# A change to a kernel

A Trainium2 kernel in raw Bass. Each change is traced through the code before it is run; then its result is given, and at the end why.

## The inputs

From the reference program:

~~~python
kernel_name = 'mk_adj_preln_d1_adj_r2_330335'
_drawn_inputs = setup_inputs
def setup_inputs(seed: int=0):
    np.random.seed(seed)
    _w = jnp.asarray
    def _rec_inputs():
        import jax
        import jax.numpy as jnp
        _gk = jax.random.key(seed)
        x = -0.003407 + 1.001 * jax.random.normal(jax.random.fold_in(_gk, 1), (64, 128, 128), jnp.float32)
        _a = jax.random.bernoulli(jax.random.fold_in(_gk, 2), 0.015625, (64, 128, 128))
        _a = jnp.logical_or(_a, jnp.swapaxes(_a, -1, -2))
        _a = jnp.logical_or(_a, jnp.eye(128, dtype=bool))
        _af = _a.astype(jnp.float32)
        _af = _af * jax.random.uniform(jax.random.fold_in(_gk, 3), (64, 128, 128), jnp.float32, 0.05, 1)
        adj = _af
        return (x, adj)
    x, adj = _rec_inputs()
    def _L0_gnn_setup():
        import jax, jax.numpy as jnp
        import numpy as np
        B, S, H, HID = (1, 512, 128, 128)
        LN_EPS = 1e-05
        def _layernorm(y, gamma, beta):
            mu = jnp.mean(y, axis=-1, keepdims=True)
            var = jnp.mean(jnp.square(y - mu), axis=-1, keepdims=True)
            return (y - mu) * jax.lax.rsqrt(var + LN_EPS) * gamma + beta
        key = jax.random.key(seed)
        ks = jax.random.split(key, 8)
        x = jax.random.normal(ks[0], (B, S, H), dtype=jnp.float32)
        adj = jax.random.uniform(ks[1], (B, S, S), dtype=jnp.float32)
        W1 = jax.random.normal(ks[2], (2 * H, HID), dtype=jnp.float32) / np.sqrt(2 * H)
        b1 = jnp.zeros((HID,), dtype=jnp.float32)
        W2 = jax.random.normal(ks[3], (HID, HID), dtype=jnp.float32) / np.sqrt(HID)
        b2 = jnp.zeros((HID,), dtype=jnp.float32)
        gamma = jnp.ones((HID,), dtype=jnp.float32)
        beta = jnp.zeros((HID,), dtype=jnp.float32)
        return {'x': x, 'adj': adj, 'W1': W1, 'b1': b1, 'W2': W2, 'b2': b2, 'gamma': gamma, 'beta': beta}
    _L0_gnn_all = _L0_gnn_setup()
    _L0_gnn_in = {k: v for k, v in _L0_gnn_all.items() if k in ('W1', 'b1', 'W2', 'b2', 'gamma', 'beta')}
    del _L0_gnn_all
    return {'x': x, 'adj': adj, 'L0_gnn_W1': _L0_gnn_in['W1'], 'L0_gnn_b1': _L0_gnn_in['b1'], 'L0_gnn_W2': _L0_gnn_in['W2'], 'L0_gnn_b2': _L0_gnn_in['b2'], 'L0_gnn_gamma': _L0_gnn_in['gamma'], 'L0_gnn_beta': _L0_gnn_in['beta']}
def setup_inputs(seed=0):
    import zlib
    import numpy as np
    out = dict(_drawn_inputs(seed))
    spreads = {'L0_gnn_b1': (0.0, 0.1),
     'L0_gnn_b2': (0.0, 0.1),
     'L0_gnn_gamma': (1.0, 0.2),
     'L0_gnn_beta': (0.0, 0.1)}
    factors = {}
    for name, (base, spread) in spreads.items():
        noise = np.random.default_rng([zlib.crc32(name.encode()), seed]).standard_normal(out[name].shape)
        drawn = base * np.exp(spread * noise) if base else spread * noise
        out[name] = jnp.asarray(drawn.astype(out[name].dtype))
    for name, factor in factors.items():
        out[name] = (out[name] * factor).astype(out[name].dtype)
    return out
~~~

## The kernel

This version passes the check below.

~~~python
import concourse.bass as bass
from concourse import mybir
from contextlib import ExitStack
def gnn_layer(nc, x, adj, w1, b1, w2, b2, gamma, beta, out):
    F32, F32R, F16, BF16, I32 = (mybir.dt.float32, mybir.dt.float32r, mybir.dt.float16,
                                 mybir.dt.bfloat16, mybir.dt.int32)
    ALU, ACT, AX = mybir.AluOpType, mybir.ActivationFunctionType, mybir.AxisListType
    BATCHES, NODES, FEAT = x.shape
    P = 128
    CHUNKS = 6
    EDGES = CHUNKS * P
    HALF = EDGES // 2
    WINDOWS = -(-NODES * NODES // EDGES)
    GB = 4
    GROUPS = BATCHES // GB
    BODY = 2 * GB
    HEAD = 2 * GB
    LOOPED = BATCHES - HEAD - BODY
    EPS = 1e-05
    assert NODES == P and FEAT == P and LOOPED % BODY == 0
    x_d = x.rearrange("b n f -> n b f")
    adj_d = adj.rearrange("b n m -> n b m")
    out_d = out.rearrange("b n f -> n b f")
    ctx = ExitStack()
    with ctx:
        def sb(name, shape, dt=F32):
            return ctx.enter_context(nc.sbuf_tensor(name, shape, dt))
        def pb(name, shape, dt=F32):
            return ctx.enter_context(nc.psum_tensor(name, shape, dt))
        def sem(name):
            return ctx.enter_context(nc.semaphore(name))
        ident = sb("ident", [P, P])
        before = sb("before", [P, P], BF16)
        upto = sb("upto", [P, P], BF16)
        minus_half = sb("minus_half", [P, CHUNKS])
        eps_x = sb("eps_x", [P, GB])
        eps_z = sb("eps_z", [P, CHUNKS])
        tri = sb("tri", [P, P])
        ones = sb("ones", [P, P], BF16)
        ones_f = sb("ones_f", [P, P])
        position_f = sb("position_f", [P, EDGES])
        position = sb("position", [P, EDGES], F16)
        number = sb("number", [P, EDGES], F16)
        number_col = sb("number_col", [P, CHUNKS])
        restart = sb("restart", [P, GB * P], BF16)
        w1_sb = sb("w1_sb", [P, 2 * P])
        b1_col = sb("b1_col", [P, 1])
        w2_in = sb("w2_in", [P, P])
        w2_c = sb("w2_c", [P, P])
        b2_all = sb("b2_all", [P, P])
        b2_c = sb("b2_c", [P, P])
        b2_part = sb("b2_part", [P, 3, P], BF16)
        b2_rest = sb("b2_rest", [P, 2, P])
        b2_rows = sb("b2_rows", [P, 3, P], BF16)
        b2_k = sb("b2_k", [P, P], BF16)
        mean_w = sb("mean_w", [P, 2])
        gamma_all = sb("gamma_all", [P, P])
        gamma_s = sb("gamma_s", [P, P])
        beta_all = sb("beta_all", [P, P])
        window = sb("window", [P, 1])
        most = sb("most", [P, GB])
        most_1 = sb("most_1", [P, 1])
        most_i = sb("most_i", [P, 1], I32)
        x_g = [sb(f"x_g{i}", [P, GB, P]) for i in range(2)]
        adj_g = [sb(f"adj_g{i}", [P, GB, P]) for i in range(2)]
        res_g = [sb(f"res_g{i}", [P, GB, P]) for i in range(2)]
        out_g = [sb(f"out_g{i}", [P, GB, P]) for i in range(2)]
        edge_g = [sb(f"edge_g{i}", [P, GB * P], BF16) for i in range(2)]
        rank_g = [sb(f"rank_g{i}", [P, GB * P]) for i in range(2)]
        count_g = sb("count_g", [P, GB], BF16)
        bound_g = [sb(f"bound_g{i}", [P, 2 * GB]) for i in range(2)]
        stats_g = sb("stats_g", [P, GB, 6])
        mv_g = [sb(f"mv_g{i}", [P, GB, 2]) for i in range(2)]
        rstd_g = [sb(f"rstd_g{i}", [P, GB]) for i in range(2)]
        degree_g = [sb(f"degree_g{i}", [P, GB]) for i in range(2)]
        r = sb("r", [P, P])
        rT = sb("rT", [P, P])
        numbers = [sb(f"numbers{i}", [P, P], F32R) for i in range(2)]
        past = sb("past", [P, EDGES], F16)
        src_hot = [sb(f"src_hot{i}", [P, EDGES], F32R) for i in range(2)]
        dst_hot = sb("dst_hot", [P, EDGES], F32R)
        proj_hi = [sb(f"proj_hi{i}", [P, 2 * P], F32R) for i in range(2)]
        proj_lo = [sb(f"proj_lo{i}", [P, 2 * P], F32R) for i in range(2)]
        table = [sb(f"table{i}", [P, 4 * P], F32R) for i in range(2)]
        hidden = sb("hidden", [P, EDGES])
        z_sb = [sb(f"z_sb{i}", [P, EDGES]) for i in range(2)]
        square = sb("square", [P, EDGES])
        sumsq = sb("sumsq", [P, CHUNKS])
        rstd = sb("rstd", [P, CHUNKS])
        own = sb("own", [P, EDGES], BF16)
        weight = [sb(f"weight{i}", [P, EDGES]) for i in range(4)]
        scaled = [sb(f"scaled{i}", [P, P]) for i in range(2)]
        xvar = sb("xvar", [P, GB])
        var = sb("var", [P, CHUNKS])
        beta_x = sb("beta_x", [P, P])
        bankA = pb("bankA", [P, 2, 512])
        bankZ = pb("bankZ", [P, 2, 512])
        bankW = pb("bankW", [P, CHUNKS, 2 * P])
        bankH = pb("bankH", [P, 512])
        edges_ps = bankA[:, :, 0:HALF]
        z_ps = bankZ[:, :, 0:HALF]
        out_ps = bankH[:, 0:P]
        bound_ps = bankH[:, 2 * P:2 * P + 2 * GB]
        xT_ps = bankH[:, 0:P]
        proj_ps = bankH[:, 0:2 * P]
        adjT_ps = bankH[:, 2 * P:3 * P]
        numT_ps = bankH[:, 3 * P:4 * P]
        def halves(t):
            return t.rearrange("p (a n) -> p a n", a=2)
        def chunk(t, k):
            return t[:, k * P:(k + 1) * P]
        def z_chunk(k):
            return bankZ[:, k // 3, (k % 3) * P:(k % 3 + 1) * P]
        r_done = sem("r_done")
        xT_done = sem("xT_done")
        rT_done = sem("rT_done")
        hi_done = sem("hi_done")
        lo_done = sem("lo_done")
        numbers_done = sem("numbers_done")
        past_done = sem("past_done")
        src_done = sem("src_done")
        tableT_done = sem("tableT_done")
        table_done = sem("table_done")
        adj_lo_done = sem("adj_lo_done")
        found_done = sem("found_done")
        dst_done = sem("dst_done")
        pre_done = sem("pre_done")
        hidden_done = sem("hidden_done")
        z_done = sem("z_done")
        sumsq_done = sem("sumsq_done")
        z_sb_done = sem("z_sb_done")
        var_done = sem("var_done")
        rstd_done = sem("rstd_done")
        rows_done = sem("rows_done")
        own_done = sem("own_done")
        weight_done = sem("weight_done")
        sum_done = sem("sum_done")
        scaled_done = sem("scaled_done")
        beta_done = sem("beta_done")
        base_done = sem("base_done")
        out_done = sem("out_done")
        edge_done = sem("edge_done")
        rank_done = sem("rank_done")
        count_done = sem("count_done")
        boundmm_done = sem("boundmm_done")
        bound_done = sem("bound_done")
        stats_done = sem("stats_done")
        mean_done = sem("mean_done")
        xvar_done = sem("xvar_done")
        xrstd_done = sem("xrstd_done")
        degree_done = sem("degree_done")
        x_in = [sem(f"x_in{i}") for i in range(2)]
        adj_in = [sem(f"adj_in{i}") for i in range(2)]
        res_in = [sem(f"res_in{i}") for i in range(2)]
        stored = [sem(f"stored{i}") for i in range(2)]
        params_in = sem("params_in")
        pool_set = sem("pool_set")
        const_set = sem("const_set")
        window_set = sem("window_set")
        flag_step = sem("flag_step")
        flag_set = sem("flag_set")
        block = ctx.enter_context(nc.Block())
        def reach(eng, s, value):
            if not isinstance(value, int) or value > 0:
                eng.wait_ge(s, value)
        def sweep(eng, step, done):
            for c in range(-3, HEAD):
                step(0, done, c, lambda b: 0 <= b < BATCHES)
            with eng.Fori(0, LOOPED - BODY + 1, BODY) as m:
                for c in range(HEAD, HEAD + BODY):
                    step(m, m + done, c, lambda b: True)
            for c in range(HEAD + LOOPED, BATCHES + GB):
                step(0, done, c, lambda b: 0 <= b < BATCHES)
        def sweeps(eng, make):
            sweep(eng, make(True), 0)
            if make.__name__ == "vector_steps":
                make.flag()
            eng.wait_ge(flag_set, 1)
            edges = eng.value_load(most_i[P - 1:P, 0:1], min_val=0, max_val=NODES * NODES)
            with eng.If(edges > EDGES):
                with eng.Fori(BATCHES, BATCHES * WINDOWS, BATCHES) as done:
                    if make.__name__ == "vector_steps":
                        make.advance(done)
                    sweep(eng, make(False), done)
        def groups_of(v, g):
            return (v // GB if isinstance(v, int) else v * 1 // GB) + g + 1
        def loads_of(v, g):
            return v * (16 // (2 * GB)) + 16 * (g // 2 + 1)
        @block.sync
        def _(sp):
            sp.dma_start(x_g[0][:, :, :], x_d[:, 0:GB, :]).then_inc(x_in[0], 16)
            sp.dma_start(adj_g[0][:, :, :], adj_d[:, 0:GB, :]).then_inc(adj_in[0], 16)
            for dst, src in ((w1_sb[:, 0:P], w1[0:P, :]), (w1_sb[:, P:2 * P], w1[P:2 * P, :]),
                             (b1_col[:, :], b1.rearrange("(k a) -> k a", a=1)), (w2_in[:, :], w2),
                             (b2_all[:, :], b2.partition_broadcast(P)),
                             (gamma_all[:, :], gamma.partition_broadcast(P)),
                             (beta_all[:, :], beta.partition_broadcast(P))):
                sp.dma_start(dst, src).then_inc(params_in, 16)
            def held(value):
                return value if isinstance(value, int) else sp.snap(value)
            def sync_steps(first):
                def step(m, v, c, live):
                    if c % GB == 3 and live(c - 4):
                        g = (c - 4) // GB
                        at = bass.ds(held(m + GB * g), GB)
                        sp.wait_ge(out_done, v + c - 4 + 1)
                        sp.dma_start(out_d[:, at, :], out_g[g % 2][:, :, :]).then_inc(stored[g % 2], 16)
                    g = c // GB + 1
                    if (c % GB == 0 or c == -3 and not first) and live(GB * g):
                        i = g % 2
                        at = bass.ds(held(m + GB * g), GB)
                        used = held(v + GB * (g - 1))
                        if not first:
                            used_out = held(v + GB * (g - 2) + GB)
                            last_store = held(loads_of(v, g) - 16 * GROUPS // 2)
                        if first:
                            reach(sp, base_done, used)
                        reach(sp, r_done, used)
                        reach(sp, tableT_done, used)
                        sp.dma_start(x_g[i][:, :, :], x_d[:, at, :]).then_inc(x_in[i], 16)
                        sp.dma_start(adj_g[i][:, :, :], adj_d[:, at, :]).then_inc(adj_in[i], 16)
                        if not first:
                            sp.wait_ge(stored[i], last_store)
                            sp.wait_ge(out_done, used_out)
                            sp.dma_start(res_g[i][:, :, :], out_d[:, at, :]).then_inc(res_in[i], 16)
                return step
            def all_stored(windows):
                for i in range(2):
                    sp.wait_ge(stored[i], 16 * (GROUPS // 2) * windows)
            sweep(sp, sync_steps(True), 0)
            all_stored(1)
            sp.wait_ge(flag_set, 1)
            edges = sp.value_load(most_i[P - 1:P, 0:1], min_val=0, max_val=NODES * NODES)
            with sp.If(edges > EDGES):
                with sp.Fori(BATCHES, BATCHES * WINDOWS, BATCHES) as done:
                    sweep(sp, sync_steps(False), done)
                all_stored(WINDOWS)
        @block.gpsimd
        def _(pool):
            pool.iota(position_f[:, :], [[1, EDGES]], base=0, channel_multiplier=0,
                      allow_small_or_imprecise_dtypes=True).then_inc(pool_set, 1)
            pool.iota(number_col[:, :], [[P, CHUNKS]], base=1, channel_multiplier=1,
                      allow_small_or_imprecise_dtypes=True).then_inc(pool_set, 1)
            pool.memset(ones_f[:, :], 1.0).then_inc(pool_set, 1)
            pool.memset(minus_half[:, :], -0.5).then_inc(pool_set, 1)
            pool.memset(eps_x[:, :], EPS).then_inc(pool_set, 1)
            pool.memset(eps_z[:, :], EPS * FEAT).then_inc(pool_set, 1)
            pool.wait_ge(pool_set, 6)
            for dst, op, base in ((ident, ALU.is_equal, 0), (tri, ALU.is_gt, 0)):
                pool.affine_select(out=dst[:, :], in_=ones_f[:, :], compare_op=op, fill=0.0, base=base,
                                   pattern=[[1, P]], channel_multiplier=-1).then_inc(pool_set, 1)
            def pool_steps(first):
                def step(m, v, c, live):
                    b = c
                    if live(b) and first:
                        g, k = b // GB, b % GB
                        pool.wait_ge(degree_done, (m // GB) + g + 1)
                        pool.wait_ge(x_in[g % 2], loads_of(v, g))
                        reach(pool, stored[g % 2], loads_of(v, g - 2))
                        reach(pool, base_done, v + b)
                        pool.tensor_tensor(beta_x[:, :], beta_all[:, :],
                                           degree_g[g % 2][:, k:k + 1].to_broadcast([P, P]),
                                           ALU.mult).then_inc(beta_done, 1)
                        pool.wait_ge(beta_done, v + b + 1)
                        pool.tensor_tensor(out_g[g % 2][:, k, :], x_g[g % 2][:, k, :], beta_x[:, :],
                                           ALU.add).then_inc(base_done, 1)
                    if live(c - 1):
                        b = c - 1
                        pool.wait_ge(sumsq_done, v + b + 1)
                        reach(pool, z_sb_done, v + b)
                        pool.tensor_tensor(var[:, :], sumsq[:, :], eps_z[:, :],
                                           ALU.add).then_inc(var_done, 1)
                        pool.wait_ge(var_done, v + b + 1)
                        pool.tensor_tensor(rstd[:, :], var[:, :], minus_half[:, :],
                                           ALU.pow).then_inc(rstd_done, 1)
                    b = c - 3
                    if live(b):
                        g, k = b // GB, b % GB
                        if first:
                            base = out_g[g % 2]
                            pool.wait_ge(base_done, v + b + 1)
                        else:
                            base = res_g[g % 2]
                            pool.wait_ge(res_in[g % 2], loads_of(v, g) - 16 * GROUPS // 2)
                            pool.wait_ge(stored[g % 2], loads_of(v, g - 2))
                        pool.wait_ge(scaled_done, v + b + 1)
                        pool.tensor_tensor(out_g[g % 2][:, k, :], base[:, k, :], scaled[b % 2][:, :],
                                           ALU.add).then_inc(out_done, 1)
                    if c % GB == 2 and live(c + 2):
                        g = (c + 2) // GB
                        pool.wait_ge(mean_done, groups_of(v, g))
                        reach(pool, xrstd_done, groups_of(v, g - 1))
                        pool.tensor_tensor(xvar[:, :], mv_g[g % 2][:, :, 1], eps_x[:, :],
                                           ALU.add).then_inc(xvar_done, 1)
                        pool.wait_ge(xvar_done, groups_of(v, g))
                        pool.tensor_tensor(rstd_g[g % 2][:, :], xvar[:, :], minus_half[:, 0:GB],
                                           ALU.pow).then_inc(xrstd_done, 1)
                return step
            sweeps(pool, pool_steps)
        @block.scalar
        def _(act):
            act.wait_ge(const_set, 1)
            def scalar_steps(first):
                def step(m, v, c, live):
                    if live(c + 1):
                        b = c + 1
                        act.wait_ge(xT_done, v + b + 1)
                        act.activation(rT[:, :], xT_ps, ACT.Copy).then_inc(rT_done, 1)
                    if live(c - 1):
                        b = c - 1
                        act.wait_ge(z_done, v + b + 1)
                        reach(act, rstd_done, v + b)
                        for k in range(CHUNKS):
                            last = act.activation(chunk(square, k), z_chunk(k), ACT.Square,
                                                  accum_out=sumsq[:, k:k + 1])
                        last.then_inc(sumsq_done, 1)
                    if live(c + 1):
                        b = c + 1
                        g, k = b // GB, b % GB
                        act.wait_ge(tableT_done, v + b + 1)
                        act.wait_ge(xrstd_done, groups_of(v, g))
                        act.activation(proj_hi[b % 2][:, :], proj_ps, ACT.Copy,
                                       scale=rstd_g[g % 2][:, k:k + 1]).then_inc(hi_done, 1)
                        act.activation(table[b % 2][:, 0:2 * P], bankH[:, 2 * P:4 * P], ACT.Copy)\
                           .then_inc(table_done, 1)
                    if live(c):
                        b = c
                        act.wait_ge(pre_done, v + b + 1)
                        act.activation(halves(hidden[:, :]), edges_ps, ACT.Relu, bias=b1_col[:, 0:1])\
                           .then_inc(hidden_done, 1)
                    if live(c - 1):
                        b = c - 1
                        act.wait_ge(rstd_done, v + b + 1)
                        reach(act, sum_done, v + b - 1)
                        for k in range(CHUNKS):
                            last = act.activation(chunk(z_sb[b % 2], k), z_chunk(k), ACT.Copy,
                                                  scale=rstd[:, k:k + 1])
                        last.then_inc(z_sb_done, 1)
                return step
            sweeps(act, scalar_steps)
        @block.vector
        def _(dve):
            made = [0]
            def then(ins):
                made[0] += 1
                ins.then_inc(window_set, 1)
                dve.wait_ge(window_set, made[0])
            then(dve.memset(restart[:, :], 1.0))
            dve.memset(ones[:, :], 1.0)
            dve.memset(window[:, :], 0.0)
            dve.memset(most[:, :], 0.0)
            for t in table:
                dve.memset(t[:, 3 * P:4 * P].bitcast(F32), 0.0)
            then(dve.memset(restart[:, :].rearrange("p (b n) -> p b n", b=GB)[:, :, 0:1], 0.0))
            dve.wait_ge(pool_set, 8)
            dve.tensor_copy(position[:, :], position_f[:, :])
            dve.tensor_scalar(number[:, :], position_f[:, :], 1.0, None, ALU.add)
            dve.tensor_copy(before[:, :], tri[:, :])
            then(dve.tensor_tensor(upto[:, :], tri[:, :], ident[:, :], ALU.add))
            dve.wait_ge(params_in, 16 * 7)
            dve.tensor_reduce(mean_w[:, 0:1], w2_in[:, :], AX.X, ALU.add)
            then(dve.tensor_reduce(mean_w[:, 1:2], b2_all[:, :], AX.X, ALU.add))
            then(dve.tensor_scalar(mean_w[:, :], mean_w[:, :], 1.0 / FEAT, None, ALU.mult))
            dve.tensor_scalar(w2_c[:, :], w2_in[:, :], mean_w[:, 0:1], None, ALU.subtract)
            then(dve.tensor_scalar(b2_c[:, :], b2_all[:, :], mean_w[:, 1:2], None, ALU.subtract))
            then(dve.tensor_copy(b2_part[:, 0, :], b2_c[:, :]))
            then(dve.tensor_tensor(b2_rest[:, 0, :], b2_c[:, :], b2_part[:, 0, :], ALU.subtract))
            then(dve.tensor_copy(b2_part[:, 1, :], b2_rest[:, 0, :]))
            then(dve.tensor_tensor(b2_rest[:, 1, :], b2_rest[:, 0, :], b2_part[:, 1, :], ALU.subtract))
            then(dve.tensor_copy(b2_part[:, 2, :], b2_rest[:, 1, :]))
            for n in range(3):
                last = dve.tensor_scalar(b2_rows[:, n, :], b2_part[:, n, :], ident[:, n:n + 1], None, ALU.mult)
            then(last)
            then(dve.tensor_tensor(b2_rows[:, 0, :], b2_rows[:, 0, :], b2_rows[:, 1, :], ALU.add))
            dve.tensor_tensor(b2_k[:, :], b2_rows[:, 0, :], b2_rows[:, 2, :], ALU.add)
            dve.tensor_scalar(gamma_s[:, :], gamma_all[:, :], float(FEAT) ** 0.5, None, ALU.mult)\
               .then_inc(const_set, 1)
            def vector_steps(first):
                def step(m, v, c, live):
                    if live(c - 3):
                        b = c - 3
                        dve.wait_ge(sum_done, v + b + 1)
                        reach(dve, out_done, v + b - 1)
                        dve.tensor_tensor(scaled[b % 2][:, :], out_ps, gamma_s[:, :],
                                          ALU.mult).then_inc(scaled_done, 1)
                    if c % GB == 3 and live(c + 1):
                        g = (c + 1) // GB
                        i = g % 2
                        dve.wait_ge(boundmm_done, groups_of(v, g))
                        if first:
                            dve.tensor_tensor(most[:, :], bound_ps[:, GB:2 * GB], most[:, :], ALU.max)\
                               .then_inc(flag_step, 1)
                        dve.tensor_scalar(bound_g[i][:, :], bound_ps, window[:, 0:1], None, ALU.subtract)\
                           .then_inc(bound_done, 1)
                    if live(c):
                        b = c
                        dve.wait_ge(found_done, v + b + 1)
                        dve.tensor_tensor(halves(dst_hot[:, :]), edges_ps, halves(number[:, :]),
                                          ALU.is_equal).then_inc(dst_done, 1)
                    if live(c - 1):
                        b = c - 1
                        dve.wait_ge(own_done, v + b + 1)
                        reach(dve, sum_done, v + b - 3)
                        dve.tensor_tensor(weight[b % 4][:, :].rearrange("p (k n) -> p k n", k=CHUNKS),
                                          bankW[:, :, 0:P],
                                          own[:, :].rearrange("p (k n) -> p k n", k=CHUNKS),
                                          ALU.mult).then_inc(weight_done, 1)
                    if live(c + 1):
                        b = c + 1
                        g, k = b // GB, b % GB
                        at = slice(k * P, (k + 1) * P)
                        first_edge = bound_g[g % 2][:, k:k + 1]
                        end_edge = bound_g[g % 2][:, GB + k:GB + k + 1]
                        dve.wait_ge(bound_done, groups_of(v, g))
                        dve.scalar_tensor_tensor(numbers[b % 2][:, :], rank_g[g % 2][:, at], first_edge,
                                                 edge_g[g % 2][:, at], ALU.add, ALU.mult)\
                           .then_inc(numbers_done, 1)
                        dve.tensor_scalar(past[:, :], position[:, :], end_edge, None, ALU.is_ge)\
                           .then_inc(past_done, 1)
                        dve.wait_ge(past_done, v + b + 1)
                        dve.scalar_tensor_tensor(src_hot[b % 2][:, :], position[:, :], first_edge,
                                                 past[:, :], ALU.is_ge, ALU.subtract)\
                           .then_inc(src_done, 1)
                    if c % GB == 1 and live(c + 3):
                        g = (c + 3) // GB
                        i = g % 2
                        dve.wait_ge(adj_in[i], loads_of(v, g))
                        dve.tensor_scalar(edge_g[i][:, :], adj_g[i][:, :, :].rearrange("p b n -> p (b n)"),
                                          0.0, None, ALU.not_equal).then_inc(edge_done, 1)
                        dve.wait_ge(edge_done, groups_of(v, g))
                        dve.tensor_tensor_scan(rank_g[i][:, :], restart[:, :], edge_g[i][:, :], 0.0,
                                               ALU.mult, ALU.add).then_inc(rank_done, 1)
                        dve.wait_ge(rank_done, groups_of(v, g))
                        dve.tensor_copy(count_g[:, :], rank_g[i][:, P - 1:GB * P:P]).then_inc(count_done, 1)
                    if c % GB == 2 and live(c + 2):
                        g = (c + 2) // GB
                        i = g % 2
                        dve.wait_ge(x_in[i], loads_of(v, g))
                        for k in range(GB):
                            last = dve.bn_stats(stats_g[:, k, :], x_g[i][:, k, :])
                        last.then_inc(stats_done, 1)
                        dve.wait_ge(stats_done, groups_of(v, g))
                        for k in range(GB):
                            last = dve.bn_aggr(mv_g[i][:, k, :], stats_g[:, k, :])
                        last.then_inc(mean_done, 1)
                    if c % GB == 3 and live(c + 1) and first:
                        g = (c + 1) // GB
                        dve.tensor_reduce(degree_g[g % 2][:, :], adj_g[g % 2][:, :, :], AX.X, ALU.add)\
                           .then_inc(degree_done, 1)
                    if live(c + 1):
                        b = c + 1
                        g, k = b // GB, b % GB
                        dve.wait_ge(table_done, v + b + 1)
                        dve.scalar_tensor_tensor(proj_lo[b % 2][:, :], proj_ps, rstd_g[g % 2][:, k:k + 1],
                                                 proj_hi[b % 2][:, :].bitcast(F32), ALU.mult, ALU.subtract)\
                           .then_inc(lo_done, 1)
                        dve.tensor_tensor(table[b % 2][:, 2 * P:3 * P], adjT_ps,
                                          table[b % 2][:, 0:P].bitcast(F32), ALU.subtract)\
                           .then_inc(adj_lo_done, 1)
                    if live(c + 2):
                        b = c + 2
                        g, k = b // GB, b % GB
                        dve.wait_ge(mean_done, groups_of(v, g))
                        reach(dve, xT_done, v + b)
                        dve.tensor_scalar(r[:, :], x_g[g % 2][:, k, :], mv_g[g % 2][:, k, 0:1], 0.0,
                                          ALU.subtract, ALU.max).then_inc(r_done, 1)
                    if live(c):
                        b = c
                        dve.wait_ge(rows_done, v + b + 1)
                        dve.tensor_tensor(own[:, :].rearrange("p (k n) -> p k n", k=CHUNKS),
                                          bankW[:, :, P:2 * P],
                                          number_col[:, :].unsqueeze(2).to_broadcast([P, CHUNKS, P]),
                                          ALU.is_equal).then_inc(own_done, 1)
                return step
            def flag():
                dve.wait_ge(flag_step, GROUPS)
                dve.tensor_reduce(most_1[:, :], most[:, :], AX.X, ALU.max).then_inc(flag_step, 1)
                dve.wait_ge(flag_step, GROUPS + 1)
                dve.tensor_copy(most_i[:, :], most_1[:, :]).then_inc(flag_set, 1)
            sweep(dve, vector_steps(True), 0)
            flag()
            dve.wait_ge(flag_set, 1)
            edges = dve.value_load(most_i[P - 1:P, 0:1], min_val=0, max_val=NODES * NODES)
            with dve.If(edges > EDGES):
                with dve.Fori(BATCHES, BATCHES * WINDOWS, BATCHES) as done:
                    dve.wait_ge(bound_done, groups_of(done, -1))
                    dve.tensor_scalar(window[:, :], window[:, :], float(EDGES), None, ALU.add)
                    sweep(dve, vector_steps(False), done)
        @block.tensor
        def _(pe):
            pe.wait_ge(const_set, 1)
            def tensor_steps(first):
                def step(m, v, c, live):
                    if live(c):
                        b = c
                        pe.wait_ge(src_done, v + b + 1)
                        pe.wait_ge(numbers_done, v + b + 1)
                        reach(pe, hidden_done, v + b)
                        for a in range(2):
                            last = pe.matmul(bankA[:, a, 0:HALF], numbers[b % 2][:, :],
                                             src_hot[b % 2][:, a * HALF:(a + 1) * HALF], start=True, stop=True)
                        last.then_inc(found_done, 1)
                    if live(c + 1):
                        b = c + 1
                        pe.wait_ge(r_done, v + b + 1)
                        reach(pe, lo_done, v + b)
                        reach(pe, adj_lo_done, v + b)
                        reach(pe, scaled_done, v + b - 3)
                        if b % GB == 0:
                            pe.wait_ge(bound_done, groups_of(v, b // GB))
                        pe.transpose(xT_ps, r[:, :], ident[:, :]).then_inc(xT_done, 1)
                    if live(c - 1):
                        b = c - 1
                        pe.wait_ge(hidden_done, v + b + 1)
                        reach(pe, z_sb_done, v + b)
                        for a in range(2):
                            pe.matmul(bankZ[:, a, 0:HALF].rearrange("p (k n) -> p k n", n=P), ones[:, :],
                                      b2_k[:, :].unsqueeze(1).to_broadcast([P, HALF // P, P]),
                                      start=True, stop=False, skip_group_check=True)
                            for k in range(3 * a, 3 * a + 3):
                                last = pe.matmul(z_chunk(k), chunk(hidden, k), w2_c[:, :],
                                                 start=False, stop=True, skip_group_check=True)
                        last.then_inc(z_done, 1)
                    if live(c + 1):
                        b = c + 1
                        g, k = b // GB, b % GB
                        pe.wait_ge(rT_done, v + b + 1)
                        pe.matmul(proj_ps, rT[:, :], w1_sb[:, :], start=True, stop=True)
                        pe.wait_ge(numbers_done, v + b + 1)
                        pe.wait_ge(adj_in[g % 2], loads_of(v, g))
                        pe.transpose(adjT_ps, adj_g[g % 2][:, k, :], ident[:, :])
                        pe.transpose(numT_ps, numbers[b % 2][:, :].bitcast(F32), ident[:, :])\
                          .then_inc(tableT_done, 1)
                    if live(c):
                        b = c
                        pe.wait_ge(dst_done, v + b + 1)
                        pe.wait_ge(lo_done, v + b + 1)
                        for n, (t, at, hot) in enumerate(
                                ((proj_hi, 0, src_hot[b % 2]), (proj_lo, 0, src_hot[b % 2]),
                                 (proj_hi, P, dst_hot), (proj_lo, P, dst_hot))):
                            for a in range(2):
                                last = pe.matmul(bankA[:, a, 0:HALF], t[b % 2][:, at:at + P],
                                                 hot[:, a * HALF:(a + 1) * HALF], start=(n == 0), stop=(n == 3))
                        last.then_inc(pre_done, 1)
                    if live(c):
                        b = c
                        pe.wait_ge(adj_lo_done, v + b + 1)
                        reach(pe, weight_done, v + b)
                        for k in range(CHUNKS):
                            for n in range(2):
                                last = pe.matmul(bankW[:, k, :], chunk(dst_hot, k),
                                                 table[b % 2][:, 2 * n * P:2 * (n + 1) * P],
                                                 start=(n == 0), stop=(n == 1))
                        last.then_inc(rows_done, 1)
                    if c % GB == 2 and live(c + 2):
                        g = (c + 2) // GB
                        pe.wait_ge(count_done, groups_of(v, g))
                        reach(pe, adj_lo_done, v + max(c + 2, 0))
                        reach(pe, scaled_done, v + max(c - 2, 0))
                        pe.matmul(bound_ps[:, 0:GB], before[:, :], count_g[:, :], start=True, stop=True)
                        pe.matmul(bound_ps[:, GB:2 * GB], upto[:, :], count_g[:, :], start=True, stop=True)\
                          .then_inc(boundmm_done, 1)
                    if live(c - 2):
                        b = c - 2
                        reach(pe, adj_lo_done, v + min(b + 4, BATCHES))
                        reach(pe, scaled_done, v + b)
                        pe.wait_ge(weight_done, v + b + 1)
                        pe.wait_ge(z_sb_done, v + b + 1)
                        for k in range(CHUNKS):
                            last = pe.matmul(out_ps, chunk(weight[b % 4], k), chunk(z_sb[b % 2], k),
                                             start=(k == 0), stop=(k == CHUNKS - 1))
                        last.then_inc(sum_done, 1)
                return step
            sweeps(pe, tensor_steps)
_INS = ['x', 'adj', 'L0_gnn_W1', 'L0_gnn_b1', 'L0_gnn_W2', 'L0_gnn_b2', 'L0_gnn_gamma', 'L0_gnn_beta']
def kernel(**inputs):
    import numpy as _np
    import concourse.bacc as _bacc
    from concourse import mybir as _mybir
    from concourse.bass_utils import run_bass_kernel_spmd as _run
    nc = _bacc.Bacc("TRN2", target_bir_lowering=False, num_devices=1)
    arrays, args = {}, []
    for name in _INS:
        a = _np.ascontiguousarray(inputs[name])
        arrays[f"in_{name}"] = a
        args.append(nc.dram_tensor(f"in_{name}", a.shape, _mybir.dt.from_np(a.dtype), kind="ExternalInput").ap())
    out = nc.dram_tensor("out", inputs["x"].shape, _mybir.dt.float32, kind="ExternalOutput").ap()
    gnn_layer(nc, *args, out)
    r = _run(nc, [arrays], core_ids=[0])
    return r.results[0]["out"]
~~~

## The check

Each version is built for the chip and then run in the instruction-level simulator with its race detector on. The run must end, and the outputs must be finite and agree with the reference within bounds. A version can fail by a data race, a semaphore race, a deadlock, NaN or inf, wrong values, a read of memory that it has not written, or a refusal by the build. The simulator fills memory that was never written with NaN and refuses most reads of bytes that still belong to an earlier tile.

## Change 1, to the kernel above

~~~diff
--- before.py
+++ after.py
@@ -405,6 +405,13 @@
                                           bankW[:, :, 0:P],
                                           own[:, :].rearrange("p (k n) -> p k n", k=CHUNKS),
                                           ALU.mult).then_inc(weight_done, 1)
+                    if c % GB == 2 and live(c + 2):
+                        g = (c + 2) // GB
+                        i = g % 2
+                        dve.wait_ge(x_in[i], loads_of(v, g))
+                        for k in range(GB):
+                            last = dve.bn_stats(stats_g[:, k, :], x_g[i][:, k, :])
+                        last.then_inc(stats_done, 1)
                     if live(c + 1):
                         b = c + 1
                         g, k = b // GB, b % GB
@@ -430,16 +437,12 @@
                         dve.wait_ge(edge_done, groups_of(v, g))
                         dve.tensor_tensor_scan(rank_g[i][:, :], restart[:, :], edge_g[i][:, :], 0.0,
                                                ALU.mult, ALU.add).then_inc(rank_done, 1)
-                        dve.wait_ge(rank_done, groups_of(v, g))
-                        dve.tensor_copy(count_g[:, :], rank_g[i][:, P - 1:GB * P:P]).then_inc(count_done, 1)
                     if c % GB == 2 and live(c + 2):
                         g = (c + 2) // GB
                         i = g % 2
-                        dve.wait_ge(x_in[i], loads_of(v, g))
-                        for k in range(GB):
-                            last = dve.bn_stats(stats_g[:, k, :], x_g[i][:, k, :])
-                        last.then_inc(stats_done, 1)
                         dve.wait_ge(stats_done, groups_of(v, g))
+                        dve.wait_ge(rank_done, groups_of(v, g))
+                        dve.tensor_copy(count_g[:, :], rank_g[i][:, P - 1:GB * P:P]).then_inc(count_done, 1)
                         for k in range(GB):
                             last = dve.bn_aggr(mv_g[i][:, k, :], stats_g[:, k, :])
                         last.then_inc(mean_done, 1)
~~~

### Trace

1. The diff, hunk by hunk.
 - Hunk 1: at `c % GB == 2`, the `x_in` wait and four `bn_stats` writing `stats_g` from `x_g[i]`, with `stats_done`, now stand after the weight product and before numbers(c+1).
 - Hunk 2, first part: the `c % GB == 1` block loses its `rank_done` wait and the `count_g` copy with `count_done`.
 - Hunk 2, second part: the `c % GB == 2` block loses the old `bn_stats`, keeps the `stats_done` wait, and gains the `rank_done` wait and count copy before `bn_aggr`. No shape or allocation changes.

2. Group indices. The old copy used `g = (c + 3) // GB` at c=4g-3; the new one uses `g = (c + 2) // GB` at c=4g-2. At c=-3 the scan makes group 0; at c=-2 the copy reads `rank_g[0]`, waiting for rank_done 1. A middle trip, m=8 and c=10: local g=3, `groups_of(8,3)` = 2+3+1 = 6, for global group 5; the scan at c=9 gives the same 6. The last group, 15, scans at 61-4=57 and copies at 58. Both live tests fail for group 16 (61+3=64, 62+2=64). Each group has one copy, and count_done ends at 16 per sweep.

3. Can PE now wait for a copy behind an instruction that needs PE? PE waits `count_done` at c=4g-2 after issuing found(c), tableT(c+1), pre(c) and rows(c). DVE reaches the copy after sum_done(c-3), found(c), own(c-1) and bound_done for b=c+1, whose group is g-1. Sum(c-3) belongs to PE step c-1; bound_done of g-1 comes from DVE at 4g-5. The DVE wait for rows(c) is after the copy, and PE issues rows(c) before its count wait. The edges run forward.

4. The earlier `x_in` wait: what must happen before the load? SP issues group g at c=4g-4, requiring r_done, tableT_done and, in the first sweep, base_done to reach 4g-4. R(4g-5) is DVE step 4g-7; tableT(4g-5) is PE step 4g-6; base(4g-5) is Pool step 4g-5. Pool's `mean_done` wait at 4g-6 concerns group g-1. SP's preceding store wants out_done 4g-8, from Pool 4g-6. None needs DVE's step 4g-2. For g=5, parity 1, `loads_of(0,5)` is 48, the third load.

5. Later sweeps. At c=-3, SP waits r_done and tableT_done for v-4 and loads group 0 before its `stored` wait; DVE wants it at c=-2. Group 1 loads at c=0 and is wanted at c=2; the preceding group 0 residual waits only out_done v-4 and the earlier store. It has no dependence on the current bn_stats.

6. Single `count_g`: can group g's copy overwrite bytes PE still reads for g-1? PE's two matmuls finish with boundmm_done g, counted globally as the preceding group's count. DVE waits for that value at c=4g-5, before the new write at 4g-2. For g=1, the wait at c=-1 precedes the copy at c=2. Across sweeps, DVE also waits all bound_done before resuming. The overwrite is ordered.

7. DVE read-after-write. The Trainium skill's VectorE page warns that DRAIN alone does not make it safe. The copy has `dve.wait_ge(rank_done, groups_of(v, g))`; the aggregation has `stats_done` for its own group. Numbers first reads this `rank_g` at 4g-1 after bound_done, which follows count_done and hence rank_done. The removed wait leaves no earlier reader exposed.

8. Reuse of `stats_g` and inputs. Old aggregation g-1 ended with mean_done, waited before r at step 4g-6; new bn_stats is at 4g-2. Reload of `x_g[i]` for g+2 waits r_done 4(g+1), beyond group g's aggregation and stats wait. The rank buffer is not rescanned until 4g+5, past the copy and all four numbers reads.

9. Does late `count_done` expose `bankH`? The bound matmuls still wait adj_lo_done c+2 and scaled_done c-2, covering adjT(c+1) and out(c-3) reads. ACT's projection and table reads precede table_done, which precedes adj_lo. DVE reads bounds in step c+1 after sum_done(c-2), while PE's next transpose waits bound_done. The PSUM handshakes are retained.

10. The moved operands have their old legal forms. The riskiest access is the `count_g` overwrite, closed by DVE's earlier `boundmm_done` wait. No ordering fault or value change follows; the forecast is a pass.

Verdict before the run: it passes the check (chance of passing: 96 in 100).

### Result

The version passed the check.

## Why change 1 passed

A near version failed with a data race:

~~~text
RaceCondition: Single-core race (core 0)
READ(stats_g) without proper synchronization with prior op WRITE(stats_g) which is DVE instruction #31, but this READ is only synchronized with DVE instructions through #29.
Prior Instruction I-2422 : DVE BNStats wait:S[x_in0]>=16 out=[dt.float32@stats_g_set:[[24, 128], [1, 6]]] in=[dt.float32@x_g0_set:[[512, 128], [1, 128]]] 
Current Instruction I-2426 : DVE BNStatsAggregate out=[dt.float32@mv_g0_set:[[8, 128], [1, 2]]] in=[dt.float32@stats_g_set:[[24, 128], [1, 6]]] 
~~~

From that version to this one:

~~~diff
--- before.py
+++ after.py
@@ -425,6 +425,4 @@
                         dve.tensor_scalar(past[:, :], position[:, :], end_edge, None, ALU.is_ge)\
                            .then_inc(past_done, 1)
-                        if c % GB == 2 and live(c + 2):
-                            dve.wait_ge(stats_done, groups_of(v, (c + 2) // GB))
                         dve.wait_ge(past_done, v + b + 1)
                         dve.scalar_tensor_tensor(src_hot[b % 2][:, :], position[:, :], first_edge,
@@ -440,9 +438,10 @@
                         dve.tensor_tensor_scan(rank_g[i][:, :], restart[:, :], edge_g[i][:, :], 0.0,
                                                ALU.mult, ALU.add).then_inc(rank_done, 1)
-                        dve.wait_ge(rank_done, groups_of(v, g))
-                        dve.tensor_copy(count_g[:, :], rank_g[i][:, P - 1:GB * P:P]).then_inc(count_done, 1)
                     if c % GB == 2 and live(c + 2):
                         g = (c + 2) // GB
                         i = g % 2
+                        dve.wait_ge(stats_done, groups_of(v, g))
+                        dve.wait_ge(rank_done, groups_of(v, g))
+                        dve.tensor_copy(count_g[:, :], rank_g[i][:, P - 1:GB * P:P]).then_inc(count_done, 1)
                         for k in range(GB):
                             last = dve.bn_aggr(mv_g[i][:, k, :], stats_g[:, k, :])
~~~

The easiest place to break was group 0, at `c = -2`. Its four `bn_stats` and four `bn_aggr` share the test `c % GB == 2 and live(c + 2)`, and `live(0)` holds. In the passing version `dve.wait_ge(stats_done, groups_of(v, g))` stands under that same test, before the count copy and `bn_aggr`, so the wait runs whenever the read does.

The near version had its `stats_done` wait among the numbers, `past` and `src_hot` lines, under `if live(c + 1)`. In the first sweep `live(-1)` is false, so group 0 skipped it. The message fits: I-2422 carries `S[x_in0]>=16`, the first load, and I-2426 reads `stats_g` into `mv_g0`, synchronized only through #29. That #29 is the scan covered by the `rank_done` wait is likely. No printed result shows the same skip at the start of a later sweep.

The deciding rule: a read after a write on VectorE needs a semaphore wait that covers the write, or an explicit drain, that executes between the two on every path that reaches the read. The message and the Trainium skill's VectorE page, on DRAIN and same-engine reads, both support it. The moved copy keeps its own `rank_done` wait, and `count_g` is overwritten only after an earlier `boundmm_done` wait.

On a chip. No chip run of this version is shown, and a pass in the simulator leaves that open.

The trace in hindsight. The forecast was right. Step 7 decides it: the copy has its `rank_done` wait and the aggregation its `stats_done` wait. Step 6 closes the overwrite of `count_g`: for group 1, the `boundmm_done` wait at c=-1 precedes the copy at c=2. Recounted, group 15 scans at 57 and copies at 58, and `groups_of(8, 3)` is 6. Step 7 does not say that the `stats_done` wait must run at c=-2, where `live(c + 1)` fails; the near version turns on exactly this. The pass settles the deadlock doubts of steps 3 and 4 for the simulated run; later-sweep claims in step 5 rest on the code, as no printed result shows those sweeps executing.

To carry over. When a wait is moved in a software-pipelined step, check that its live test holds on every trip where the protected read runs, the first prologue trips above all, even when reader and writer share VectorE.
